# A change to a kernel

A Trainium2 kernel in Tile for eight cores. Each change is traced through the code before it is run; then its result is given, and at the end why.

## The inputs

From the reference program:

~~~python
kernel_name = 'mk_sandwich_d1_jaxref_r4_07a4d1'
~~~

The reference program's inputs, by name, type and shape, before any split over the cores:

~~~text
L0_attn_inputs: bfloat16 [4, 512, 1024]
L0_attn_conv_w: bfloat16 [3, 1024, 768]
L0_attn_conv_b: bfloat16 [768]
L0_attn_wq: bfloat16 [256, 16, 64]
L0_attn_bq: bfloat16 [16, 64]
L0_attn_wk: bfloat16 [256, 16, 64]
L0_attn_bk: bfloat16 [16, 64]
L0_attn_wv: bfloat16 [256, 16, 64]
L0_attn_bv: bfloat16 [16, 64]
L0_attn_wo: bfloat16 [16, 64, 256]
L0_attn_bo: bfloat16 [256]
L0_attn_proj_w: bfloat16 [256, 1024]
L0_attn_proj_b: bfloat16 [1024]
L0_ffn_A: bfloat16 [4, 16, 1024]
L0_ffn_B: bfloat16 [4, 1024, 16]
L0_ffn_Wr: bfloat16 [4, 1024]
~~~

## The kernel

This version passes the check below. Parts that the changes do not touch are left out, as marked.

~~~python
# ... lines 1 to 4 stand in the diff
from concourse import mybir
from concourse.libnrt import (
    PhysicalAddress,
    get_dma_mask_from_physical,
    logical_to_physical_core_id,
)
from concourse.masks import make_causal_mask, make_identity
BF = mybir.dt.bfloat16
H = mybir.dt.float16
F32 = mybir.dt.float32
ALU = mybir.AluOpType
ACT = mybir.ActivationFunctionType
AX = mybir.AxisListType
EPS = 1e-5
NODE = 128
CHIP = 8
def input_shard_spec():
    return {}
@functools.cache
def _route(phys, logical, node_id_4):
    base = logical - logical % CHIP
    pd = logical_to_physical_core_id(base, node_id_4, trn_type="TRN2")
    assert pd // CHIP == phys // CHIP
    mask = get_dma_mask_from_physical(phys, pd)
    pa = PhysicalAddress.from_phys(pd)
    return pa.rid, pa.pnc, mask, logical % CHIP
def kernel(tc, ins, outs):
    nc = tc.nc
    v, s, g, pe, sp = nc.vector, nc.scalar, nc.gpsimd, nc.tensor, nc.sync
    x_in = ins["L0_attn_inputs"].rearrange("b s d -> (b s) d")
    out = outs[0].rearrange("b s d -> (b s) d").rearrange("(r t p) d -> t p r d", r=8, t=2)
    from contextlib import ExitStack
    with ExitStack() as st:
        wp = st.enter_context(tc.sbuf_pool(name="w", bufs=1))
        ap = st.enter_context(tc.sbuf_pool(name="a", bufs=2))
        sm = st.enter_context(tc.sbuf_pool(name="s", bufs=4))
        pp = st.enter_context(tc.psum_pool(name="p", bufs=1))
        def ps(shape, dt=F32, tag="m"):
            return pp.tile(shape, dt, name=tag, tag=tag, bufs=1 if tag in ("cv", "v") else 2)
# ... lines 44 to 48 left out
        for tap in TAPS:
            for k0, n in ((0, 3), (3, 3), (6, 2)) if tap == 1 else ((0, 4), (4, 4)):
                w = wp.tile([128, n, 512], BF, name=f"cqk{tap}_{k0}")
# ... lines 52 to 54 left out
            w = wp.tile([128, 8, 256], BF, name=f"cv{tap}")
# ... lines 56 to 62 left out
        def load(pairs):
            for w, d in pairs:
                sp.dma_start(out=w[:], in_=d)
        s.dma_start(out=qk_chunks[0][0][:], in_=qk_chunks[0][1])
        s.preload_act_table_set("natural_log_exp_and_others")
        pid = sp.partition_id()
        par = pid % 2
        halo_row = (pid // 2) * 512 + 256 - par
        x_sb = []
        for t in range(2):
            xt = wp.tile([128, 1024], BF, name=f"x{t}")
            sp.dma_start(out=xt[:], in_=x_in[bass.ds(pid * 256 + t * 128, 128), :])
            x_sb.append(xt)
        load(qk_chunks[1:3])
        xh = wp.tile([1, 1024], BF, name="xh")
        sp.dma_start(out=xh[:], in_=x_in[bass.ds(halo_row, 1), :])
        msk_d = nc.inline_tensor(np.array([[0, 1], [1, 0]], dtype=ml_dtypes.bfloat16), name="halo_mask")
        hm = wp.tile([1, 2], BF, name="hm")
        sp.dma_start(out=hm[:], in_=msk_d[bass.ds(par, 1), :])
        load(qk_chunks[3:])
        AW = wp.tile([68, 1024], BF, name="AW")
        Bn = wp.tile([128, 4, 8, 16], BF, name="Bn")
        bias_rows = wp.tile([32, 128], BF, name="bias_rows")
        pb = wp.tile([1, 1024], BF, name="pb")
        wq, wk, wv = (wp.tile([128, 2, 1024], BF, name=nm) for nm in ("wq", "wk", "wv"))
        load([(w, ins[f"L0_attn_{nm}"].rearrange("(k p) h e -> p k (h e)", p=128))
              for w, nm in ((wq, "wq"), (wk, "wk"), (wv, "wv"))])
        load(v_chunks)
        pw = wp.tile([128, 2, 1024], BF, name="pw")
        sp.dma_start(out=AW[0:64, :], in_=ins["L0_ffn_A"].rearrange("e r f -> (e r) f"))
        sp.dma_start(out=pw[:], in_=ins["L0_attn_proj_w"].rearrange("(k p) d -> p k d", p=128))
        sp.dma_start(out=Bn[:], in_=ins["L0_ffn_B"].rearrange("e (p j) r -> p e j r", p=128))
        wo = wp.tile([128, 8, 256], BF, name="wo")
        sp.dma_start(
            out=wo[:],
            in_=ins["L0_attn_wo"].rearrange("h e w -> (h e) w").rearrange("(k p) w -> p k w", p=128),
        )
        warm = wp.tile([128, 512], BF, name="warm")
# ... lines 101 to 106 stand in the diff
        g.tensor_copy(out=identh[:], in_=ident[:])
        g.dma_start(out=bias_rows[0:6, :], in_=ins["L0_attn_conv_b"].rearrange("(a p) -> a p", p=128))
        r0 = 6
        for nm in ("bq", "bv"):
            g.dma_start(
                out=bias_rows[r0:r0 + 8, :],
                in_=ins[f"L0_attn_{nm}"].rearrange("h e -> (h e)").rearrange("(a p) -> a p", p=128),
            )
            r0 += 8
        g.dma_start(out=bias_rows[22:24, :], in_=ins["L0_attn_bo"].rearrange("(a p) -> a p", p=128))
        g.dma_start(out=bias_rows[24:32, :], in_=ins["L0_attn_proj_b"].rearrange("(a p) -> a p", p=128))
        g.dma_start(out=AW[64:68, :], in_=ins["L0_ffn_Wr"][:, :])
        g.dma_start(out=pb[:], in_=ins["L0_attn_proj_b"].rearrange("(a p) -> a p", a=1))
        cmask = wp.tile([128, 128], F32, name="cmask")
        make_causal_mask(nc, cmask[:], mask_val=-1e9)
        ones = wp.tile([1, 128], BF, name="ones")
        g.memset(ones[:], 1.0)
        low = wp.tile([128, 4, 4], F32, name="low")
        g.memset(low[:], 1.0)
        g.affine_select(out=low[:], in_=low[:], pattern=[[1, 4], [-1, 4]], compare_op=ALU.is_gt, fill=0.0, base=0,
                        channel_multiplier=0)
        def rstd_of(var_ap, p=128, scale=1.0):
            r = sm.tile([128, 1], F32, name="rstd", tag="rstd")
            ln = sm.tile([128, 1], F32, name="ln", tag="ln")
            s.activation(out=ln[:p], in_=var_ap, func=ACT.Ln, bias=eps_t[:p], scale=scale)
            s.activation(out=r[:p], in_=ln[:p], func=ACT.Exp, scale=-0.5)
            return r
        def stats(src, p=128):
            sts = sm.tile([128, 2, 6], F32, name="sts", tag="sts")
            for h in range(2):
                v.bn_stats(out=sts[:p, h, :], in_=src[h])
            mv = sm.tile([128, 2], F32, name="mv", tag="mv")
            v.bn_aggr(out=mv[:p], in_=sts[:p].rearrange("p a b -> p (a b)"))
            return mv
        xT = [wp.tile([128, 8, 130], H, name=f"xT{t}") for t in range(2)]
        cT = [[wp.tile([128, 2, 128], H, name=f"cT{t}_{c}") for c in range(3)] for t in range(2)]
        xr = [None] * 2
        vhs = []
        for t in range(2):
            vh = wp.tile([128, 16, 65], H, name=f"vh{t}")
            g.memset(vh[:, :, 64:65], 1.0)
            vhs.append(vh)
        AWT = wp.tile([128, 8, 69], H, name="AWT")
        g.memset(AWT[:, :, 68:69], 1.0)
        sts = [wp.tile([128, 2, 6], F32, name=f"xsts{t}") for t in range(2)]
        xn = [wp.tile([128, 1024], H, name=f"xn{t}") for t in range(2)]
        xmv = [wp.tile([128, 2], F32, name=f"xmv{t}") for t in range(2)]
        tps = [None] * 2
        wps = ps([128, 512])
# ... lines 156 to 158 left out
        def bn(t, h):
            v.bn_stats(out=sts[t][:, h, :], in_=x_sb[t][:, h * 512:(h + 1) * 512])
        def aggr(t):
            v.bn_aggr(out=xmv[t][:], in_=sts[t][:].rearrange("p a b -> p (a b)"))
            ln = wp.tile([128, 1], F32, name=f"xln{t}")
            xr[t] = wp.tile([128, 1], F32, name=f"xr{t}")
            s.activation(out=ln[:], in_=xmv[t][:, 1:2], func=ACT.Ln, bias=eps_t[:])
            s.activation(out=xr[t][:], in_=ln[:], func=ACT.Exp, scale=-0.5)
        def norm(t):
            v.tensor_scalar(out=xn[t][:], in0=x_sb[t][:], scalar1=xmv[t][:, 0:1], scalar2=xr[t][:], op0=ALU.subtract,
                            op1=ALU.mult)
            tps[t] = [ps([128, 4, 128], H, tag="sy"[t]) for _ in range(2)]
            for k in range(8):
                pe.transpose(tps[t][k // 4][:, k % 4, :], xn[t][:, k * 128:(k + 1) * 128], identh[:])
            s.copy(out=xT[t][:, 0:4, 1:129], in_=tps[t][0][:])
        def evac(t):
            v.tensor_copy(out=xT[t][:, 4:8, 1:129], in_=tps[t][1][:])
        def edge(src, dst, a, b):
            for h in range(2):
                v.tensor_copy(out=xT[dst][:, 4 * h:4 * h + 4, b:b + 1], in_=tps[src][h][:, :, a:a + 1])
        def conv_out(t, c, src):
            if c != 1:
                v.tensor_tensor(out=cT[t][c][:], in0=src, in1=cb[:, 2 * c:2 * c + 2].unsqueeze(2).to_broadcast([128, 2, 128]),
                                op=ALU.add)
            else:
                for j in range(2):
                    s.activation(out=cT[t][c][:, j, :], in_=src[:, j, :], func=ACT.Identity, bias=cb[:, 2 * c + j:2 * c + j + 1])
        c0 = [ps([128, 2, 128], tag=tag) for tag in ("cv", "v")]
        def conv0(lo, hi):
            for i in range(lo, hi):
                tap, k = order[i]
                for c in range(2):
                    for j in range(2):
                        pe.matmul(c0[c][:, j, :], lhsT=cweight(c, tap, k, j), rhs=xT[0][:, k, tap:tap + 128],
                                  start=i == 0 and j == 0, stop=i == 23, skip_group_check=True)
        def conv_rest():
            for t, c, tag in ((1, 0, "cv"), (0, 2, "v"), (1, 1, "cv"), (1, 2, "cv")):
                cp = ps([128, 2, 128], tag=tag)
                for j in range(2):
                    for i, (tap, k) in enumerate(order):
                        pe.matmul(cp[:, j, :], lhsT=cweight(c, tap, k, j), rhs=xT[t][:, k, tap:tap + 128],
# ... lines 200 to 203 left out
        filler = conv_rest()
        def fill(n):
            for _ in range(n):
                next(filler, None)
        heads = [[8 * (u // 2) + 2 * i + u % 2 for i in range(4)] for u in range(4)]
        qh = [wp.tile([128, 8, 128], H, name=f"qh{t}") for t in range(2)]
        kh = [wp.tile([128, 8, 128], H, name=f"kh{t}") for t in range(2)]
        o = [wp.tile([128, 16, 64], H, name=f"o{t}") for t in range(2)]
        oT = [wp.tile([128, 8, 128], H, name=f"oT{t}") for t in range(2)]
        S, nm, P, PT, sps, tpu = {}, {}, {}, {}, {}, {}
        def qk(t, c, w):
            for hh in range(2):
                hs = slice(4 * hh, 4 * hh + 4)
                pt = ps([128, 4, 128])
                for j in range(4):
                    h = 4 * hh + j
                    for k in range(2):
                        pe.matmul(pt[:, j, :], lhsT=w[:, k, h * 128:(h + 1) * 128], rhs=cT[t][c][:, k, :],
                                  start=k == 0, stop=k == 1)
                if c == 0:
                    v.scalar_tensor_tensor(out=qh[t][:, hs, :], in0=pt[:], scalar=0.125,
                                           in1=bq8[:, hs].unsqueeze(2).to_broadcast([128, 4, 128]),
                                           op0=ALU.mult, op1=ALU.add)
                else:
                    s.copy(out=kh[t][:, hs, :], in_=pt[:])
        def vproj(t):
            for n in range(2):
# ... lines 231 to 237 stand in the diff
            for i, h in enumerate(heads[u]):
                pe.matmul(sp_[:, i, :], lhsT=qh[t][rows, h // 2, :], rhs=kh[t][rows, h // 2, :], start=True, stop=True)
            sps[t, u] = sp_
        def rowmax(t, u):
            S[t, u] = ap.tile([128, 4, 128], F32, name="S", tag="S", bufs=3)
            mx = sm.tile([128, 4], F32, name="mx", tag="mx")
            nm[t, u] = sm.tile([128, 4], F32, name="nm", tag="nm")
            for i in range(4):
                v.tensor_tensor_reduce(out=S[t, u][:, i, :], in0=sps[t, u][:, i, :], in1=cmask[:], scale=1.0, scalar=-3e38,
                                       op0=ALU.add, op1=ALU.max, accum_out=mx[:, i:i + 1])
            v.tensor_scalar(out=nm[t, u][:], in0=mx[:], scalar1=-1.0, scalar2=None, op0=ALU.mult)
        def expo(t, u):
            P[t, u] = ap.tile([128, 4, 128], H, name="P", tag="P", bufs=3)
            for i in range(4):
                s.activation(out=P[t, u][:, i, :], in_=S[t, u][:, i, :], func=ACT.Exp, bias=nm[t, u][:, i:i + 1])
        def trans(t, u):
            tpu[t, u] = ps([128, 4, 128], H)
            for i in range(4):
                pe.transpose(tpu[t, u][:, i, :], P[t, u][:, i, :], identh[:])
        def pcopy(t, u, eng):
            PT[t, u] = wp.tile([128, 4, 128], H, name=f"PT{t}{u}")
            (s.copy if eng is s else v.tensor_copy)(out=PT[t, u][:], in_=tpu[t, u][:])
        def pv(t, u):
            op = ps([128, 4, 65], tag="vm"[t])
            for i, h in enumerate(heads[u]):
                pe.matmul(op[:, i, :], lhsT=PT[t, u][:, i, :], rhs=vhs[t][:, h, :], start=True, stop=True)
            rs = sm.tile([128, 4], F32, name="rs", tag="rs")
            v.reciprocal(out=rs[:].unsqueeze(2), in_=op[:, :, 64:65])
            h0 = 8 * (u // 2) + u % 2
            v.tensor_tensor(out=o[t][:, h0:h0 + 7:2, :], in0=op[:, :, 0:64],
                            in1=rs[:].unsqueeze(2).to_broadcast([128, 4, 64]), op=ALU.mult)
        def otrans(t, gq):
            tp = ps([128, 4, 128], H, tag="vm"[t])
            for i in range(4):
                h = 8 * gq + 2 * i
                pe.transpose(tp[:, i, :], o[t][:, h:h + 2, :].rearrange("p a b -> p (a b)"), identh[:])
            (s.copy if gq == 0 else v.tensor_copy)(out=oT[t][:, 4 * gq:4 * gq + 4, :], in_=tp[:])
        BT = wp.tile([64, 1024], H, name="BT")
        Bc = wp.tile([128, 8, 64], H, name="Bc")
        Ghi = wp.tile([64, 64], H, name="Ghi")
        Glo = wp.tile([64, 64], BF, name="Glo")
        mX = [wp.tile([128, 68], F32, name=f"mX{t}") for t in range(2)]
        pbA = wp.tile([1, 68], H, name="pbA")
        pbc = wp.tile([1, 1024], H, name="pbc")
        pwc = wp.tile([128, 2, 1024], H, name="pwc")
        PA = wp.tile([128, 2, 68], H, name="PA")
        bo2 = wp.tile([128, 2], F32, name="bo2")
        def prep_a():
            asum = wp.tile([68, 1], F32, name="asum")
            ajunk = wp.tile([68, 1024], BF, name="ajunk")
            s.activation(out=ajunk[:], in_=AW[:], func=ACT.Copy, accum_out=asum[:])
            amean = wp.tile([68, 1], F32, name="amean")
            v.tensor_scalar(out=amean[:], in0=asum[:], scalar1=1.0 / 1024, scalar2=None, op0=ALU.mult)
            AWc = wp.tile([68, 1024], H, name="AWc")
            v.tensor_scalar(out=AWc[:], in0=AW[:], scalar1=amean[:], scalar2=None, op0=ALU.subtract)
            awp = ps([128, 8, 68], H, tag="y")
# ... lines 294 to 307 stand in the diff
            v.tensor_copy(out=pbA[:], in_=pap[:, 0:68])
            pbm = wp.tile([1, 1], F32, name="pbm")
            v.tensor_scalar(out=pbm[:], in0=pap[:, 68:69], scalar1=1.0 / 1024, scalar2=None, op0=ALU.mult)
            v.tensor_scalar(out=pbc[:], in0=pb[:], scalar1=pbm[:], scalar2=None, op0=ALU.subtract)
        def prep_b():
            Bj = wp.tile([128, 8, 64], BF, name="Bj")
            g.tensor_copy(out=Bj[:].rearrange("p j (e r) -> p e j r", e=4), in_=Bn[:])
            btp = ps([64, 8, 128], BF, tag="y")
            for j in range(8):
                pe.transpose(btp[:, j, :], Bj[:, j, :], ident[:])
            BT0 = wp.tile([64, 1024], F32, name="BT0")
            bsum = wp.tile([64, 1], F32, name="bsum")
            s.activation(out=BT0[:].rearrange("r (p j) -> r j p", j=8), in_=btp[:], func=ACT.Identity, accum_out=bsum[:])
# ... lines 321 to 345 stand in the diff
            v.tensor_scalar(out=pwc[:, w, :], in0=pw[:, w, :], scalar1=pmean[:], scalar2=None, op0=ALU.subtract)
        def prep_o():
            b2 = ps([128, 2], tag="y")
            for w in range(2):
                for k in range(8):
# ... lines 351 to 356 stand in the diff
            bn(0, 1)
            aggr(0)
            bn(1, 0)
            norm(0)
            bn(1, 1)
            evac(0)
            warmup(3)
            aggr(1)
            conv0(0, 4)
            norm(1)
            edge(0, 1, 127, 0)
            conv0(4, 8)
            evac(1)
            edge(1, 0, 0, 129)
            hmv = stats([xh[:, 0:512], xh[:, 512:1024]], p=1)
            r = rstd_of(hmv[:1, 1:2], p=1)
            xhn = wp.tile([1, 1024], H, name="xhn")
            v.tensor_scalar(out=xhn[:], in0=xh[:], scalar1=hmv[:1, 0:1], scalar2=r[:1], op0=ALU.subtract, op1=ALU.mult)
            conv0(8, 16)
            hp = ps([128, 8, 2])
            for k in range(8):
                pe.matmul(hp[:, k, :], lhsT=xhn[:, k * 128:(k + 1) * 128], rhs=hm[:], start=True, stop=True)
            v.tensor_copy(out=xT[0][:, :, 0:1], in_=hp[:, :, 0:1])
            v.tensor_copy(out=xT[1][:, :, 129:130], in_=hp[:, :, 1:2])
            bp = ps([128, 32], BF)
            pe.transpose(bp[:], bias_rows[:], ident[:32, :32])
            biasT = wp.tile([128, 32], F32, name="biasT")
            v.tensor_copy(out=biasT[:], in_=bp[:])
            biasB = wp.tile([128, 32], BF, name="biasB")
            v.tensor_copy(out=biasB[:], in_=bp[:])
            cb, bvb, bo, pbT = biasT[:, 0:6], biasB[:, 14:22], biasT[:, 22:24], biasB[:, 24:32]
            bq8 = wp.tile([128, 8], F32, name="bq8")
            v.tensor_scalar(out=bq8[:], in0=biasT[:, 6:14], scalar1=0.125, scalar2=None, op0=ALU.mult)
# ... lines 390 to 553 stand in the diff
~~~

## The check

Each version is built for the chip and then run in the instruction-level simulator with its race detector on. The run must end, and the outputs must be finite and agree with the reference within bounds. A version can fail by a data race, a semaphore race, a deadlock, NaN or inf, wrong values, a read of memory that it has not written, or a refusal by the build. The simulator fills memory that was never written with NaN and refuses most reads of bytes that still belong to an earlier tile. Tile gives a tile its slot at its first write; tiles of one tag take their slots in the order in which the code first writes them, while other ready work may be reordered; a deadlock over slots is found when the kernel is built. The race detector takes semaphore waits and drains, with what follows from them, as order. Queue order serves between TensorE's matmuls and transposes, except in the row-tile case below; on another engine it does not order a compute instruction's write after an earlier compute instruction's read, whatever the distance. It also counts as data races, when nothing orders them, two engines on one PSUM bank and 32-partition quadrant, reads included; two matmuls from different row tiles of one tiling mode into one bank and quadrant; and two Pool instructions in which different Q7 cores both read or both write the same 16 partitions, the cores being counted from each operand's start partition. A wait on an engine's compute instruction covers its earlier compute instructions. Most reads of SBUF or PSUM bytes last written under another tensor's name are refused, padding included.

## Change 1, to the kernel above

~~~diff
--- before.py
+++ after.py
@@ -1,4 +1,5 @@
 import functools
+import math
 import ml_dtypes
 import numpy as np
 import concourse.bass as bass
@@ -101,6 +102,8 @@
         v.memset(warm[:], 0.0)
         eps_t = wp.tile([128, 1], F32, name="eps_t")
         v.memset(eps_t[:], EPS)
+        ln4_t = wp.tile([128, 1], F32, name="ln4_t")
+        v.memset(ln4_t[:], math.log(4.0))
         ident = wp.tile([128, 128], BF, name="ident")
         make_identity(nc, ident[:])
         identh = wp.tile([128, 128], H, name="identh")
@@ -231,7 +234,7 @@
                 pt = ps([128, 8, 64], tag="vm"[t])
                 for k in range(2):
                     pe.matmul(pt[:], lhsT=cT[t][2][:, k, :], rhs=wv[:, k, n * 512:(n + 1) * 512], start=k == 0, stop=k == 1)
-                s.copy(out=vhs[t][:, 8 * n:8 * n + 8, 0:64], in_=pt[:])
+                (s.copy if n == 0 else v.tensor_copy)(out=vhs[t][:, 8 * n:8 * n + 8, 0:64], in_=pt[:])
         def scores(t, u):
             rows = slice(64 * (u % 2), 64 * (u % 2) + 64)
             sp_ = ps([128, 4, 128], tag="s")
@@ -294,14 +297,14 @@
             for k in range(8):
                 pe.transpose(awp[:, k, :], AWc[:, k * 128:(k + 1) * 128], identh[:68, :68])
             v.tensor_copy(out=AWT[:, :, 0:68], in_=awp[:])
-        def prep_x():
-            for t in range(2):
-                xs = wp.tile([128, 1], F32, name=f"xs{t}")
-                v.reciprocal(out=xs[:], in_=xr[t][:])
-                xp = ps([128, 68], tag="y")
-                for k in range(8):
-                    pe.matmul(xp[:], lhsT=xT[t][:, k, 1:129], rhs=AWT[:, k, 0:68], start=k == 0, stop=k == 7)
-                v.tensor_scalar(out=mX[t][:], in0=xp[:], scalar1=xs[:], scalar2=None, op0=ALU.mult)
+        def prep_x(t):
+            xs = wp.tile([128, 1], F32, name=f"xs{t}")
+            v.reciprocal(out=xs[:], in_=xr[t][:])
+            xp = ps([128, 68], tag="y")
+            for k in range(8):
+                pe.matmul(xp[:], lhsT=xT[t][:, k, 1:129], rhs=AWT[:, k, 0:68], start=k == 0, stop=k == 7)
+            v.tensor_scalar(out=mX[t][:], in0=xp[:], scalar1=xs[:], scalar2=None, op0=ALU.mult)
+        def prep_p():
             pap = ps([1, 69], tag="y")
             for k in range(8):
                 pe.matmul(pap[:], lhsT=pbT[:, k:k + 1], rhs=AWT[:, k, :], start=k == 0, stop=k == 7)
@@ -321,25 +324,27 @@
             bmean = wp.tile([64, 1], F32, name="bmean")
             v.tensor_scalar(out=bmean[:], in0=bsum[:], scalar1=1.0 / 1024, scalar2=None, op0=ALU.mult)
             v.tensor_scalar(out=BT[:], in0=BT0[:], scalar1=bmean[:], scalar2=None, op0=ALU.subtract)
-        def prep_g():
+        def prep_g1():
             bcp = ps([128, 8, 64], H, tag="y")
             for j in range(8):
                 pe.transpose(bcp[:, j, :], BT[:, j * 128:(j + 1) * 128], identh[:64, :64])
             s.copy(out=Bc[:], in_=bcp[:])
+        def prep_g2():
             gp = ps([64, 64], tag="y")
             for j in range(8):
                 pe.matmul(gp[:], lhsT=Bc[:, j, :], rhs=Bc[:, j, :], start=j == 0, stop=j == 7)
             v.tensor_copy(out=Ghi[:], in_=gp[:])
             v.tensor_tensor(out=Glo[:], in0=gp[:], in1=Ghi[:], op=ALU.subtract)
-        def prep_w(w):
+        pwT = [wp.tile([128, 8, 128], BF, name=f"pwT{w}") for w in range(2)]
+        def prep_w1(w):
             tp = ps([128, 8, 128], BF, tag="y")
             for k in range(8):
                 pe.transpose(tp[:, k, :], pw[:, w, k * 128:(k + 1) * 128], ident[:])
-            pwT = ap.tile([128, 8, 128], BF, name="pwT", tag="pwT")
-            s.copy(out=pwT[:], in_=tp[:])
+            s.copy(out=pwT[w][:], in_=tp[:])
+        def prep_w2(w):
             pp_ = ps([128, 69], tag="y")
             for k in range(8):
-                pe.matmul(pp_[:], lhsT=pwT[:, k, :], rhs=AWT[:, k, :], start=k == 0, stop=k == 7)
+                pe.matmul(pp_[:], lhsT=pwT[w][:, k, :], rhs=AWT[:, k, :], start=k == 0, stop=k == 7)
             pmean = wp.tile([128, 1], F32, name=f"pmean{w}")
             v.tensor_scalar(out=pmean[:], in0=pp_[:, 68:69], scalar1=1.0 / 1024, scalar2=None, op0=ALU.mult)
             v.tensor_copy(out=PA[:, w, :], in_=pp_[:, 0:68])
@@ -351,6 +356,133 @@
                     pe.matmul(b2[:, w:w + 1], lhsT=wo[:, k, w * 128:(w + 1) * 128], rhs=bvb[:, k:k + 1], start=k == 0,
                               stop=k == 7)
             v.tensor_tensor(out=bo2[:], in0=b2[:], in1=bo, op=ALU.add)
+        recv = [wp.tile([128, 4, 8, 256], BF, name=f"recv{t}") for t in range(2)]
+        coll = tc.collective(replica_groups=[list(range(8))], shared_outs=[r_[:] for r_ in recv], sems=8)
+        cc = st.enter_context(coll)
+        T = [{} for _ in range(2)]
+        def small(t, name, n):
+            T[t][name] = sm.tile([128, n], F32, name=name, tag=name)
+            return T[t][name]
+        def out_proj(t):
+            o2 = T[t]["o2"] = ap.tile([128, 2, 128], H, name="o2", tag="o2")
+            o2p = ps([128, 2, 128], tag=("v", "cv")[t])
+            for w in range(2):
+                for k in range(8):
+                    pe.matmul(o2p[:, w, :], lhsT=wo[:, k, w * 128:(w + 1) * 128], rhs=oT[t][:, k, :], start=k == 0, stop=k == 7)
+            v.tensor_tensor(out=o2[:], in0=o2p[:], in1=bo2[:].unsqueeze(2).to_broadcast([128, 2, 128]), op=ALU.add)
+        def bias_y(t):
+            T[t]["yp"] = [ps([128, 512], tag="ys"[t]) for _ in range(2)]
+            for n in range(2):
+                pe.matmul(T[t]["yp"][n][:], lhsT=ones[:], rhs=pbc[:, n * 512:(n + 1) * 512], start=True, stop=False)
+        def proj(t):
+            o2, yp = T[t]["o2"], T[t]["yp"]
+            for n in range(2):
+                for k in range(2):
+                    pe.matmul(yp[n][:], lhsT=o2[:, k, :], rhs=pwc[:, k, n * 512:(n + 1) * 512], start=False, stop=k == 1)
+            mp = T[t]["mp"] = ps([128, 68], tag=("v", "cv")[t])
+            pe.matmul(mp[:], lhsT=ones[:], rhs=pbA[:], start=True, stop=False)
+            for k in range(2):
+                pe.matmul(mp[:], lhsT=o2[:, k, :], rhs=PA[:, k, :], start=False, stop=k == 1)
+        def y_stats(t):
+            yp = T[t]["yp"]
+            sq, c2, sqe = small(t, "sq", 2), small(t, "c2", 2), small(t, "sqe", 1)
+            for n in range(2):
+                junk = ap.tile([128, 512], BF, name="junk", tag="junk")
+                s.activation(out=junk[:], in_=yp[n][:], func=ACT.Square, scale=1.0 / 32, accum_out=sq[:, n:n + 1])
+                m = 1 - n
+                junk2 = ap.tile([128, 512], BF, name="junk2", tag="junk2")
+                v.tensor_tensor_reduce(out=junk2[:], in0=yp[m][:], in1=x_sb[t][:, m * 512:(m + 1) * 512], scale=2.0 / 1024,
+                                       scalar=0.0 if n == 0 else c2[:, 0:1], op0=ALU.mult, op1=ALU.add,
+                                       accum_out=c2[:, n:n + 1])
+                if n == 0:
+                    s.activation(out=sqe[:], in_=sq[:, 0:1], func=ACT.Identity, bias=eps_t[:])
+            r, ln = small(t, "r", 1), small(t, "ln", 1)
+            s.activation(out=ln[:], in_=sq[:, 1:2], func=ACT.Ln, bias=sqe[:])
+            s.activation(out=r[:], in_=ln[:], func=ACT.Exp, scale=-0.5)
+            vy = small(t, "vy", 1)
+            v.tensor_tensor(out=vy[:], in0=sq[:, 0:1], in1=sq[:, 1:2], op=ALU.add)
+        def yr(t, n):
+            x1 = T[t].setdefault("x1", None) or T[t].__setitem__("x1", ap.tile([128, 1024], H, name="x1", tag="x1")) or T[t]["x1"]
+            yr_ = ap.tile([128, 512], H, name="yr", tag="yr")
+            cs = slice(n * 512, (n + 1) * 512)
+            s.activation(out=yr_[:], in_=T[t]["yp"][n][:], func=ACT.Copy, scale=T[t]["r"][:])
+            g.tensor_tensor(out=x1[:, cs], in0=yr_[:], in1=x_sb[t][:, cs], op=ALU.add)
+        def logits(t):
+            r, vy, c2 = T[t]["r"], T[t]["vy"], T[t]["c2"]
+            m2 = small(t, "m2", 68)
+            v.scalar_tensor_tensor(out=m2[:], in0=T[t]["mp"][:], scalar=r[:], in1=mX[t][:], op0=ALU.mult, op1=ALU.add)
+            t1, v1 = small(t, "t1", 1), small(t, "v1", 1)
+            v.scalar_tensor_tensor(out=t1[:], in0=vy[:], scalar=r[:], in1=c2[:, 1:2], op0=ALU.mult, op1=ALU.add)
+            nmx, d = small(t, "nmx", 1), small(t, "d", 4)
+            v.tensor_reduce(out=nmx[:], in_=m2[:, 64:68], axis=AX.X, op=ALU.max, negate=True)
+            v.scalar_tensor_tensor(out=v1[:], in0=t1[:], scalar=r[:], in1=xmv[t][:, 1:2], op0=ALU.mult, op1=ALU.add)
+            v.tensor_scalar(out=d[:], in0=m2[:, 64:68], scalar1=nmx[:], scalar2=0.25, op0=ALU.add, op1=ALU.mult)
+            lg = m2[:, 64:68]
+            lj = lg.unsqueeze(1).to_broadcast([128, 4, 4])
+            le = lg.unsqueeze(2).to_broadcast([128, 4, 4])
+            gt = sm.tile([128, 4, 4], F32, name="gt", tag="gt")
+            eq = sm.tile([128, 4, 4], F32, name="eq", tag="eq")
+            rank = small(t, "rank", 4)
+            g.tensor_tensor(out=eq[:], in0=lj, in1=le, op=ALU.is_equal)
+            g.tensor_tensor(out=eq[:], in0=eq[:], in1=low[:], op=ALU.mult)
+            g.tensor_tensor(out=gt[:], in0=lj, in1=le, op=ALU.is_gt)
+            g.tensor_tensor(out=gt[:], in0=gt[:], in1=eq[:], op=ALU.add)
+            g.tensor_tensor(out=gt[:, :, 0:2], in0=gt[:, :, 0:2], in1=gt[:, :, 2:4], op=ALU.add)
+            g.tensor_tensor(out=rank[:], in0=gt[:, :, 0], in1=gt[:, :, 1], op=ALU.add)
+        def gate_exp(t):
+            ln1, r4, ex = small(t, "ln1", 1), small(t, "r4", 1), small(t, "ex", 4)
+            s.activation(out=ln1[:], in_=T[t]["v1"][:], func=ACT.Ln, bias=eps_t[:])
+            s.activation(out=r4[:], in_=ln1[:], func=ACT.Exp, scale=-0.5, bias=ln4_t[:])
+            s.activation(out=ex[:], in_=T[t]["d"][:], func=ACT.Exp, scale=r4[:])
+        def gate(t):
+            gs, ge, rg, sc = small(t, "gs", 1), small(t, "ge", 4), small(t, "rg", 1), small(t, "sc", 1)
+            v.scalar_tensor_tensor(out=ge[:], in0=T[t]["rank"][:], scalar=1.5, in1=T[t]["ex"][:], op0=ALU.is_lt, op1=ALU.mult,
+                                   accum_out=gs[:])
+            v.tensor_tensor(out=sc[:], in0=T[t]["r4"][:], in1=gs[:], op=ALU.divide)
+            mg = T[t]["mg"] = sm.tile([128, 4, 16], H, name="mg", tag="mg")
+            v.scalar_tensor_tensor(out=mg[:], in0=T[t]["m2"][:, 0:64].rearrange("p (e r) -> p e r", e=4), scalar=sc[:],
+                                   in1=ge[:].unsqueeze(2).to_broadcast([128, 4, 16]), op0=ALU.mult, op1=ALU.mult)
+            mtp = ps([64, 128], H, tag=("v", "cv")[t])
+            pe.transpose(mtp[:], mg[:].rearrange("p e r -> p (e r)"), identh[:])
+            mgT = T[t]["mgT"] = sm.tile([64, 128], H, name="mgT", tag="mgT")
+            s.copy(out=mgT[:], in_=mtp[:])
+        def delta(t):
+            mgT = T[t]["mgT"]
+            qp = ps([128, 64], tag=("v", "cv")[t])
+            pe.matmul(qp[:], lhsT=mgT[:], rhs=Ghi[:], start=True, stop=False)
+            pe.matmul(qp[:], lhsT=mgT[:], rhs=Glo[:], start=False, stop=True)
+            dp = T[t]["dp"] = [ps([128, 512], tag="ys"[t]) for _ in range(2)]
+            for n in range(2):
+                pe.matmul(dp[n][:], lhsT=mgT[:], rhs=BT[:, n * 512:(n + 1) * 512], start=True, stop=True)
+            vd, ln2, rd = small(t, "vd", 1), small(t, "ln2", 1), small(t, "rd", 1)
+            junk3 = sm.tile([128, 64], BF, name="junk3", tag="junk3")
+            v.tensor_tensor_reduce(out=junk3[:], in0=qp[:], in1=T[t]["mg"][:].rearrange("p e r -> p (e r)"), scale=1.0 / 1024,
+                                   scalar=0.0, op0=ALU.mult, op1=ALU.add, accum_out=vd[:])
+            s.activation(out=ln2[:], in_=vd[:], func=ACT.Ln, bias=eps_t[:])
+            s.activation(out=rd[:], in_=ln2[:], func=ACT.Exp, scale=-0.5)
+        def final(t):
+            for n in range(2):
+                cs = slice(n * 512, (n + 1) * 512)
+                fin = ap.tile([128, 512], BF, name=f"fin{n}", tag=f"fin{n}")
+                v.scalar_tensor_tensor(out=fin[:], in0=T[t]["dp"][n][:], scalar=T[t]["rd"][:], in1=T[t]["x1"][:, cs], op0=ALU.mult,
+                                       op1=ALU.add)
+                send(t, n, fin)
+        def send(t, n, fin):
+            for arm in tc.SwitchCoreId([mybir.EngineType.Pool], n=4 * NODE):
+                rid, pnc, mask, rank_ = _route(arm.pa.phys, arm.logical, arm.node_id_4)
+                for q in range(2):
+                    cc.remote_dma(recv[t][:, 2 * n + q, rank_, :], fin[:, q * 256:(q + 1) * 256],
+                                  remote_sem=cc.sems[4 * t + 2 * n + q], pid=pnc, routing_id=rid, dma_engine_mask=mask)
+                if rank_ == 0:
+                    total = 0
+                    for c in range(8):
+                        pc = logical_to_physical_core_id(arm.logical + c, arm.node_id_4, trn_type="TRN2")
+                        total += bin(_route(pc, arm.logical + c, arm.node_id_4)[2]).count("1")
+                    for q in range(2):
+                        cc.wait_inc(cc.sems[4 * t + 2 * n + q], total, acquire=[recv[t][:, 2 * n + q]])
+            for q in range(2):
+                c = (2 * n + q) * 256
+                sp.dma_start(out=out[t][:, :, c:c + 256], in_=recv[t][:, 2 * n + q], cond=pid == 0)
         with tc.manual_schedule(engines={mybir.EngineType.PE, mybir.EngineType.Activation, mybir.EngineType.DVE}):
             warmup(17)
             bn(0, 0)
@@ -390,164 +522,113 @@
             conv0(16, 24)
             for c in range(2):
                 conv_out(0, c, c0[c][:])
-            def softmax_units(t, gaps, extra):
-                scores(t, 0)
-                rowmax(t, 0)
-                scores(t, 1)
-                expo(t, 0)
-                rowmax(t, 1)
-                expo(t, 1)
-                fill(gaps[0])
-                for u in range(4):
-                    trans(t, u)
-                    if u < 2:
-                        scores(t, u + 2)
-                        rowmax(t, u + 2)
-                    pcopy(t, u, s if u % 2 == 0 else v)
-                    if u < 2:
-                        expo(t, u + 2)
-                    extra[u]()
-                    fill(gaps[1 + u])
-            nop = lambda: None
             fill(9)
             qk(0, 0, wq)
             fill(8)
             qk(0, 1, wk)
             fill(9)
-            softmax_units(0, (26, 14, 14, 14, 2), [nop] * 4)
-            fill(4)
-        recv = [wp.tile([128, 4, 8, 256], BF, name=f"recv{t}") for t in range(2)]
-        coll = tc.collective(replica_groups=[list(range(8))], shared_outs=[r_[:] for r_ in recv], sems=8)
-        cc = st.enter_context(coll)
-        def rest(t, oT):
-            o2 = ap.tile([128, 2, 128], H, name="o2", tag="o2")
-            o2p = ps([128, 2, 128], tag=("v", "cv")[t])
-            for o in range(2):
-                for k in range(8):
-                    pe.matmul(o2p[:, o, :], lhsT=wo[:, k, o * 128:(o + 1) * 128], rhs=oT[:, k, :], start=k == 0, stop=k == 7)
-            v.tensor_tensor(out=o2[:], in0=o2p[:], in1=bo2[:].unsqueeze(2).to_broadcast([128, 2, 128]), op=ALU.add)
-            yp = [ps([128, 512], tag="ys"[t]) for _ in range(2)]
-            sq = sm.tile([128, 2], F32, name="sq", tag="sq")
-            c2 = sm.tile([128, 2], F32, name="c2", tag="c2")
-            for n in range(2):
-                cs = slice(n * 512, (n + 1) * 512)
-                pe.matmul(yp[n][:], lhsT=ones[:], rhs=pbc[:, cs], start=True, stop=False)
-                for k in range(2):
-                    pe.matmul(yp[n][:], lhsT=o2[:, k, :], rhs=pwc[:, k, cs], start=False, stop=k == 1)
-            for n in range(2):
-                junk = ap.tile([128, 512], BF, name="junk", tag="junk")
-                s.activation(out=junk[:], in_=yp[n][:], func=ACT.Square, scale=1.0 / 32, accum_out=sq[:, n:n + 1])
-                m = 1 - n
-                junk2 = ap.tile([128, 512], BF, name="junk2", tag="junk2")
-                v.tensor_tensor_reduce(out=junk2[:], in0=yp[m][:], in1=x_sb[t][:, m * 512:(m + 1) * 512], scale=2.0 / 1024,
-                                       scalar=0.0 if n == 0 else c2[:, 0:1], op0=ALU.mult, op1=ALU.add,
-                                       accum_out=c2[:, n:n + 1])
-            mp = ps([128, 68], tag=("v", "cv")[t])
-            pe.matmul(mp[:], lhsT=ones[:], rhs=pbA[:], start=True, stop=False)
-            for k in range(2):
-                pe.matmul(mp[:], lhsT=o2[:, k, :], rhs=PA[:, k, :], start=False, stop=k == 1)
-            vy = sm.tile([128, 1], F32, name="vy", tag="vy")
-            v.tensor_tensor(out=vy[:], in0=sq[:, 0:1], in1=sq[:, 1:2], op=ALU.add)
-            r = rstd_of(vy[:])
-            t1 = sm.tile([128, 1], F32, name="t1", tag="t1")
-            v.scalar_tensor_tensor(out=t1[:], in0=vy[:], scalar=r[:], in1=c2[:, 1:2], op0=ALU.mult, op1=ALU.add)
-            v1 = sm.tile([128, 1], F32, name="v1", tag="v1")
-            v.scalar_tensor_tensor(out=v1[:], in0=t1[:], scalar=r[:], in1=xmv[t][:, 1:2], op0=ALU.mult, op1=ALU.add)
-            r2 = rstd_of(v1[:])
-            m2 = sm.tile([128, 68], F32, name="m2", tag="m2")
-            v.scalar_tensor_tensor(out=m2[:], in0=mp[:], scalar=r[:], in1=mX[t][:], op0=ALU.mult, op1=ALU.add)
-            lg = m2[:, 64:68]
-            nmx = sm.tile([128, 1], F32, name="nmx", tag="nmx")
-            v.tensor_reduce(out=nmx[:], in_=lg, axis=AX.X, op=ALU.max, negate=True)
-            d = sm.tile([128, 4], F32, name="d", tag="d")
-            v.tensor_scalar(out=d[:], in0=lg, scalar1=nmx[:], scalar2=None, op0=ALU.add)
-            ex = sm.tile([128, 4], F32, name="ex", tag="ex")
-            s.activation(out=ex[:], in_=d[:], func=ACT.Exp, scale=r2[:])
-            lj = lg.unsqueeze(1).to_broadcast([128, 4, 4])
-            le = lg.unsqueeze(2).to_broadcast([128, 4, 4])
-            gt = sm.tile([128, 4, 4], F32, name="gt", tag="gt")
-            v.tensor_tensor(out=gt[:], in0=lj, in1=le, op=ALU.is_gt)
-            eq = sm.tile([128, 4, 4], F32, name="eq", tag="eq")
-            v.tensor_tensor(out=eq[:], in0=lj, in1=le, op=ALU.is_equal)
-            v.tensor_tensor(out=eq[:], in0=eq[:], in1=low[:], op=ALU.mult)
-            v.tensor_tensor(out=gt[:], in0=gt[:], in1=eq[:], op=ALU.add)
-            rank = sm.tile([128, 4], F32, name="rank", tag="rank")
-            v.reduce_sum(out=rank[:], in_=gt[:], axis=AX.X)
-            r4 = sm.tile([128, 1], F32, name="r4", tag="r4")
-            v.tensor_scalar(out=r4[:], in0=r2[:], scalar1=4.0, scalar2=None, op0=ALU.mult)
-            gs = sm.tile([128, 1], F32, name="gs", tag="gs")
-            ge = sm.tile([128, 4], F32, name="ge", tag="ge")
-            v.scalar_tensor_tensor(out=ge[:], in0=rank[:], scalar=1.5, in1=ex[:], op0=ALU.is_lt, op1=ALU.mult, accum_out=gs[:])
-            rg = sm.tile([128, 1], F32, name="rg", tag="rg")
-            v.reciprocal(out=rg[:], in_=gs[:])
-            gate = sm.tile([128, 4], F32, name="gate", tag="gate")
-            v.tensor_scalar(out=gate[:], in0=ge[:], scalar1=rg[:], scalar2=r4[:], op0=ALU.mult, op1=ALU.mult)
-            mg = sm.tile([128, 4, 16], H, name="mg", tag="mg")
-            v.tensor_tensor(out=mg[:], in0=m2[:, 0:64].rearrange("p (e r) -> p e r", e=4),
-                            in1=gate[:].unsqueeze(2).to_broadcast([128, 4, 16]), op=ALU.mult)
-            x1 = ap.tile([128, 1024], H, name="x1", tag="x1")
-            yr = ap.tile([128, 512], H, name="yr", tag="yr")
-            s.activation(out=yr[:], in_=yp[0][:], func=ACT.Copy, scale=r[:])
-            g.tensor_tensor(out=x1[:, 0:512], in0=yr[:], in1=x_sb[t][:, 0:512], op=ALU.add)
-            mtp = ps([64, 128], H, tag=("v", "cv")[t])
-            pe.transpose(mtp[:], mg[:].rearrange("p e r -> p (e r)"), identh[:])
-            mgT = sm.tile([64, 128], H, name="mgT", tag="mgT")
-            s.copy(out=mgT[:], in_=mtp[:])
-            v.scalar_tensor_tensor(out=x1[:, 512:1024], in0=yp[1][:], scalar=r[:], in1=x_sb[t][:, 512:1024], op0=ALU.mult,
-                                   op1=ALU.add)
-            qp = ps([128, 64], tag=("v", "cv")[t])
-            pe.matmul(qp[:], lhsT=mgT[:], rhs=Ghi[:], start=True, stop=False)
-            pe.matmul(qp[:], lhsT=mgT[:], rhs=Glo[:], start=False, stop=True)
-            dp = [ps([128, 512], tag="ys"[t]) for _ in range(2)]
-            for n in range(2):
-                pe.matmul(dp[n][:], lhsT=mgT[:], rhs=BT[:, n * 512:(n + 1) * 512], start=True, stop=True)
-            vd = sm.tile([128, 1], F32, name="vd", tag="vd")
-            junk3 = sm.tile([128, 64], BF, name="junk3", tag="junk3")
-            v.tensor_tensor_reduce(out=junk3[:], in0=qp[:], in1=mg[:].rearrange("p e r -> p (e r)"), scale=1.0 / 1024, scalar=0.0,
-                                   op0=ALU.mult, op1=ALU.add, accum_out=vd[:])
-            rd = rstd_of(vd[:])
-            for n in range(2):
-                cs = slice(n * 512, (n + 1) * 512)
-                fin = ap.tile([128, 512], BF, name=f"fin{n}", tag=f"fin{n}")
-                v.scalar_tensor_tensor(out=fin[:], in0=dp[n][:], scalar=rd[:], in1=x1[:, cs], op0=ALU.mult, op1=ALU.add)
-                send(t, n, fin)
-        def send(t, n, fin):
-            for arm in tc.SwitchCoreId([mybir.EngineType.Pool], n=4 * NODE):
-                rid, pnc, mask, rank_ = _route(arm.pa.phys, arm.logical, arm.node_id_4)
-                for q in range(2):
-                    cc.remote_dma(recv[t][:, 2 * n + q, rank_, :], fin[:, q * 256:(q + 1) * 256],
-                                  remote_sem=cc.sems[4 * t + 2 * n + q], pid=pnc, routing_id=rid, dma_engine_mask=mask)
-                if rank_ == 0:
-                    total = 0
-                    for c in range(8):
-                        pc = logical_to_physical_core_id(arm.logical + c, arm.node_id_4, trn_type="TRN2")
-                        total += bin(_route(pc, arm.logical + c, arm.node_id_4)[2]).count("1")
-                    for q in range(2):
-                        cc.wait_inc(cc.sems[4 * t + 2 * n + q], total, acquire=[recv[t][:, 2 * n + q]])
-            for q in range(2):
-                c = (2 * n + q) * 256
-                sp.dma_start(out=out[t][:, :, c:c + 256], in_=recv[t][:, 2 * n + q], cond=pid == 0)
-        vproj(0)
-        for u in range(4):
-            pv(0, u)
-            if u % 2:
-                otrans(0, u // 2)
-        fill(47)
-        qk(1, 0, wq)
-        qk(1, 1, wk)
-        softmax_units(1, (0, 0, 0, 0, 0), [nop] * 4)
-        prep_a()
-        prep_x()
-        prep_w(0)
-        prep_w(1)
-        prep_o()
-        prep_b()
-        prep_g()
-        fill(1000)
-        vproj(1)
-        rest(0, oT[0])
-        for u in range(4):
-            pv(1, u)
-            if u % 2:
-                otrans(1, u // 2)
-        rest(1, oT[1])
+            scores(0, 0)
+            rowmax(0, 0)
+            scores(0, 1)
+            expo(0, 0)
+            rowmax(0, 1)
+            expo(0, 1)
+            fill(26)
+            trans(0, 0)
+            scores(0, 2)
+            rowmax(0, 2)
+            pcopy(0, 0, s)
+            expo(0, 2)
+            fill(14)
+            trans(0, 1)
+            scores(0, 3)
+            pcopy(0, 1, v)
+            rowmax(0, 3)
+            expo(0, 3)
+            prep_a()
+            fill(14)
+            trans(0, 2)
+            pcopy(0, 2, s)
+            fill(8)
+            prep_w1(0)
+            fill(8)
+            trans(0, 3)
+            pcopy(0, 3, v)
+            fill(2)
+            prep_w1(1)
+            prep_x(0)
+            vproj(0)
+            prep_x(1)
+            fill(6)
+            prep_p()
+            fill(6)
+            pv(0, 0)
+            prep_w2(0)
+            prep_b()
+            pv(0, 1)
+            fill(10)
+            pv(0, 2)
+            prep_w2(1)
+            otrans(0, 0)
+            fill(6)
+            pv(0, 3)
+            prep_g1()
+            fill(20)
+            otrans(0, 1)
+            prep_o()
+            prep_g2()
+            fill(2)
+            qk(1, 0, wq)
+            bias_y(0)
+            out_proj(0)
+            qk(1, 1, wk)
+            scores(1, 0)
+            rowmax(1, 0)
+            scores(1, 1)
+            expo(1, 0)
+            proj(0)
+            rowmax(1, 1)
+            y_stats(0)
+            expo(1, 1)
+            fill(12)
+            logits(0)
+            trans(1, 0)
+            scores(1, 2)
+            gate_exp(0)
+            pcopy(1, 0, s)
+            rowmax(1, 2)
+            expo(1, 2)
+            yr(0, 0)
+            yr(0, 1)
+            fill(14)
+            gate(0)
+            trans(1, 1)
+            scores(1, 3)
+            pcopy(1, 1, v)
+            rowmax(1, 3)
+            fill(6)
+            delta(0)
+            expo(1, 3)
+            fill(14)
+            trans(1, 2)
+            pcopy(1, 2, s)
+            fill(100)
+            final(0)
+            trans(1, 3)
+            vproj(1)
+            pcopy(1, 3, v)
+            for u in range(4):
+                pv(1, u)
+                if u % 2:
+                    otrans(1, u // 2)
+            bias_y(1)
+            out_proj(1)
+            proj(1)
+            y_stats(1)
+            logits(1)
+            gate_exp(1)
+            yr(1, 0)
+            yr(1, 1)
+            gate(1)
+            delta(1)
+            final(1)
~~~

### Trace

1. The hunks in order.
- Import of `math`.
- New `ln4_t` [128,1] F32 in `wp`, set by `v.memset`.
- `vproj`: the n=1 evacuation moves to VectorE.
- `prep_x(t)` is split from `prep_p`, `prep_g1` from `prep_g2`, `prep_w1` from `prep_w2`; `pwT` becomes two `wp` tiles.
- `recv`, the collective, and `rest` cut into `out_proj`, `bias_y`, `proj`, `y_stats`, `yr`, `logits`, `gate_exp`, `gate`, `delta`, `final`, all defined before the manual schedule. The rank work moves to Pool.
- The whole body now lies inside `manual_schedule`, interleaved with `fill`. PSUM tags: m, s, y with 2 slots each, cv and v with 1, so 8 banks.

2. Conv generator counts. Lines 200 to 203 are left out. `for j in range(2)` over 24 entries gives 48 matmuls a conv, and the old counts fit one yield per matmul: 9+8+9+26+14+14+14+2+4 = 100 before the old `vproj(0)`, and 147 before the old `qk(1, 1, wk)`. New: 26, 52, 66, 80, 88, 96, 98 before `vproj(0)`. Conv (0,2) is second and needs 96. 98 suffices. Next come 104, 110, 120, 126, 146, 148 before `qk(1, 0, wq)`; cT[1][1] needs 144. Then 160, 174, 180, 194 and `fill(100)` before `vproj(1)`; cT[1][2] needs 192. On that count each read has its writer traced earlier.

3. Does the open conv hold a slot that another tile needs? Conv (1,2) holds cv from step 145 to 192. In that span t=0 work picks `("v", "cv")[t]` = v. The first t=1 user of cv is `out_proj(1)`, after `fill(100)`. Tag v: conv (0,2) is evacuated at 96, then come two `vproj(0)` tiles, four `pv`, two `otrans`, `o2p`, `mp`, `mtp` and `qp`. Each is read before the next is written; `mp` lives from `proj(0)` to `m2` in `logits(0)`, with no v tile between. One slot is enough.

4. Tag y. `awp`, two `tp`, two `xp`, `pap`, `pp_`, `btp`, `pp_`, `bcp`, `b2`, `gp` are each evacuated inside their own function. `bias_y(0)` then takes both slots until `yr(0, 1)`. Between those calls stand `out_proj`, `qk`, `scores`, `trans`, `proj`, which use v, m, s, m, v. `dp` in `delta(0)` follows `yr(0, 1)`. No y tile is asked for while both are held.

5. Tag s. `scores(0,2)` follows `rowmax(0,0)`, `scores(0,3)` follows `rowmax(0,1)`, `scores(1,0)` and `scores(1,1)` follow `rowmax(0,2)` and `rowmax(0,3)`. `scores(1,2)` follows `rowmax(1,0)`, and `scores(1,3)` follows `rowmax(1,1)`. `bias_y(1)` takes both after `rowmax(1,3)`. The row tiles at partitions 0 and 64 meet in a bank only after a VectorE read, whose dependency orders the later TensorE write.

6. Tag m. Every `trans` is followed by its `pcopy` before another m tile, except at the end: `trans(1, 3)`, `vproj(1)`, `pcopy(1, 3, v)`. Can the manual order close a cycle? tpu(1,3) holds slot A until `pcopy`. `vproj` n=0 takes B, freed by `s.copy`. n=1 needs a slot; were it forced to A, its matmul would wait for `pcopy`, which stands on VectorE behind the new `v.tensor_copy` of n=1. That would be a deadlock. Slots come from a free pool at first write, and B is free once the n=0 `s.copy` is done, a ScalarE instruction that waits for nothing later. So n=1 takes B, and VectorE reaches `pcopy`. It closes on slot choice alone, with no spare slot.

7. SBUF rings. S has 3: S(0,3) needs `expo(0,0)`, and S(1,3) needs `expo(1,0)`, both earlier. P has 3: P(0,3) needs `trans(0,0)`, and P(1,3) needs `trans(1,0)`; earlier too. `mx`, `nm` have 4. The `small` tags see one tile per t, and the shared "ln" tag has its readers next to its writers. `rg` is allocated and never written, so it never takes a slot. `pwT` merely moves 4 KiB from one pool to another, and `recv` is unchanged; growth is a few small tiles.

8. First writes of the moved reads. `prep_a` gives AWT before `prep_x(0)`, `prep_p`, `prep_w2`. `prep_b` gives BT before `prep_g1`, and Bc precedes `prep_g2`. `pbc` and `pbA` come from `prep_p`; PA and `pwc` for both w precede `proj(0)`; `bo2` precedes `out_proj(0)`. `otrans(0,0)` reads heads 0 to 7, which `pv(0,0)` and `pv(0,1)` wrote; `otrans(0,1)` follows `pv(0,3)`. vhs columns 0:64 are written by two engines over disjoint heads, and column 64 by the memset.

9. `yr` and its chained `or`: for n=0 `setdefault` stores None, `__setitem__` returns None, and the last term yields the tile. For n=1 `setdefault` returns that tile, taken as truthy, so both halves land in one x1. `final` reads both after both Pool adds.

10. Algebra. ln = Ln(sq1 + sq0 + eps), as before. r4 = exp(-0.5·ln1 + ln 4) = 4·rstd; d carries 0.25, so d·r4 = (lg − max)·rstd. sc = r4/gs and mg = m2·sc·ge equal the old gate product. Rank: gt[:, :, 0:2] plus gt[:, :, 2:4], then columns 0 and 1 added, sums four terms. The x1 second half now passes through H first, as the first half did.

11. Operands. Pool reads m2, low, gt, eq, yr, x_sb, all SBUF, and all start at partition 0, so each Q7 core stays on its 16 partitions. The Trainium skill does not list comparisons among Pool's elementwise operations; `affine_select` with `is_gt` is a different instruction, so some doubt remains. In `y_stats` ScalarE and VectorE start on different yp banks; their swap at n=1 is a same-bank pair, which the per-bank tracking serializes.

12. Could rank 0's Pool wait in `send(0, n)` block the second half for ever? Other cores send their t=0 data without needing rank 0's later Pool work, and the eight semaphores are distinct by `4 * t + 2 * n + q`. The wait ends when all arms have sent. Entering the collective earlier changes no index.

13. `bias_y` opens its group with `start=True, stop=False`, long before `proj` continues it. The PSUM page clears has_written bits per bank and quadrant; no other tile enters those banks meanwhile, so the partial sum survives.

14. Forecast: nothing found fails on the printed lines. The riskiest access is the n=1 tile of `vproj(1)` in tag m, closed by `s.copy` freeing the n=0 slot; Pool comparisons and the sends inside the manual schedule are lesser doubts. A pass is expected.

Verdict before the run: it passes the check (chance of passing: 73 in 100).

### Result

The version was refused by the build.

~~~text
AssertionError: tensor_tensor on nc.gpsimd: is_equal with in0 dt.float32, in1 dt.float32 and out dt.float32 has no Pool-engine datapath: with a floating-point out the Pool engine runs only pow, or add, subtract and mult on floating-point inputs (neuron-cc: NCC_IBIR766 "the Pool engine only supports pow/add/subtract/mult for float TensorTensor", or NCC_IXCG966 / NCC_IXCG083 when in0 is a 32- or 64-bit integer); use nc.vector.tensor_tensor
~~~

## Trying a fix

Step 11 doubted this: Pool has no datapath for `is_equal` with dt.float32 inputs and output, only pow, add, subtract and mult. The `eq` comparison in `logits` stops the build; the `is_gt` into `gt` breaks the same rule. Both can go to VectorE; the mult and adds may stay.

~~~diff
--- before.py
+++ after.py
@@ -424,7 +424,7 @@
             eq = sm.tile([128, 4, 4], F32, name="eq", tag="eq")
             rank = small(t, "rank", 4)
-            g.tensor_tensor(out=eq[:], in0=lj, in1=le, op=ALU.is_equal)
+            v.tensor_tensor(out=eq[:], in0=lj, in1=le, op=ALU.is_equal)
             g.tensor_tensor(out=eq[:], in0=eq[:], in1=low[:], op=ALU.mult)
-            g.tensor_tensor(out=gt[:], in0=lj, in1=le, op=ALU.is_gt)
+            v.tensor_tensor(out=gt[:], in0=lj, in1=le, op=ALU.is_gt)
             g.tensor_tensor(out=gt[:], in0=gt[:], in1=eq[:], op=ALU.add)
             g.tensor_tensor(out=gt[:, :, 0:2], in0=gt[:, :, 0:2], in1=gt[:, :, 2:4], op=ALU.add)
~~~

The two comparisons take the engine that the kernel used for them before change 1, and Pool keeps one mult and three adds on float32. No tile or slot is added, and `m2` stands earlier on VectorE, so no cycle arises. The refusal may have hidden another fault: the `divide` in `gate`, the unwritten `rg`, tag m around `vproj(1)`, or the sends inside the manual schedule. Those keep the chance short of certain. Chance of passing: 72 in 100.

The patched version stopped with an error in the simulator.

~~~text
concourse.bass_interp.WorkerFailure: Worker process crashed during simulation: 1 (exit code 1), 2 (exit code 1), 3 (exit code 1), 4 (exit code 1), 5 (exit code 1), 6 (exit code 1), 7 (exit code 1), 8 (exit code 1)
Worker 1 raised NotImplementedError: DVE TensorTensor wait:S[DVE_88]>=113 out=[dt.float32@sc_1142_set:[[1, 128], [1, 1]]] in=[dt.float32@r4_1098_set:[[1, 128], [1, 1]], dt.float32@gs_1139_set:[[1, 128], [1, 1]]] op=AluOpType.divide  update:S[DVE_88]++1 layer=timed_kernel: divide has no VectorE implementation on trn2 (neuron-cc rejects it); use GpSimd
(The other workers' errors are in this exception's `raised`, and on stderr.)
~~~

### A second try, on top of the first

The first fault is gone: the build accepted the moved comparisons, and a second fault that it hid now shows. Worker 1's message names a DVE TensorTensor with output `sc`, inputs `r4` and `gs`, all dt.float32, and op divide, which has no VectorE implementation on trn2. That is the line of change 1 in `gate` that computes `sc` with `op=ALU.divide`. The message points to GpSimd, but the first refusal listed only pow, add, subtract and mult there for a floating-point output. The old code took `v.reciprocal` of `gs` into `rg` and multiplied. A repair has to supply r4/gs without divide. `gate` still allocates `rg` [128,1] and never writes it, so a reciprocal into `rg` and a mult into `sc` serve. No other printed line uses divide.

~~~diff
--- before.py
+++ after.py
@@ -439,5 +439,6 @@
             v.scalar_tensor_tensor(out=ge[:], in0=T[t]["rank"][:], scalar=1.5, in1=T[t]["ex"][:], op0=ALU.is_lt, op1=ALU.mult,
                                    accum_out=gs[:])
-            v.tensor_tensor(out=sc[:], in0=T[t]["r4"][:], in1=gs[:], op=ALU.divide)
+            v.reciprocal(out=rg[:], in_=gs[:])
+            v.tensor_tensor(out=sc[:], in0=T[t]["r4"][:], in1=rg[:], op=ALU.mult)
             mg = T[t]["mg"] = sm.tile([128, 4, 16], H, name="mg", tag="mg")
             v.scalar_tensor_tensor(out=mg[:], in0=T[t]["m2"][:, 0:64].rearrange("p (e r) -> p e r", e=4), scalar=sc[:],
~~~

Both operations already run on VectorE elsewhere in the kernel. `gs` is at least the exponential of the top logit's zero difference, so it is near one or above and the reciprocal is finite. `rg` now takes one of its 4 slots, with one tile per t. The build passed, so no slot deadlock stands; what stays open is, among others, a race or a wrong value in the parts after `gate`, such as `delta` and the sends. Chance of passing: 85 in 100.

The patched version passed the check.

The run confirms both cures together; only the first fault's hunks also met a run alone, which got past that refusal. It shows nothing of a chip, where the patched version was not run. The patch cures both faults and adds no extra wait beyond its data dependencies. It gives up the two comparisons on Pool and the single division; the mult and three adds of the rank stay there. No printed line needs the same mending.

## Why change 1 failed

The deciding rule is about the operation, its dtypes and the engine together: with a floating-point output, Pool's `tensor_tensor` takes arithmetic of a short list and no comparison. The refusal states it. Before the change both comparisons in `rest` were issued on `v`, outside that rule.

The second fault has its own rule: on trn2 VectorE has no division in this instruction. The run's error states it, and the build had not stopped the version over it. Before the change `v.reciprocal(out=rg[:], in_=gs[:])` and a product stood in its place.

On a chip. The build refuses this version, so no program exists and nothing reaches a chip.

The trace in hindsight. Step 11 went wrong. It reached the right place, but checked memory space and start partition and left the operation as "some doubt remains". The printed code showed `is_equal` and `is_gt` on F32 views given to `g`, and the diff showed both lines removed from `v`. The message states the exact set of Pool operations for this `tensor_tensor`, and only a reader who knew that set could be certain beforehand; the open doubt still deserved more weight than the "lesser doubts" of step 14.

Step 10 passed over `op=ALU.divide` as algebra, without asking whether VectorE's `tensor_tensor` takes it. It was the second fault, which the first run of a patch brought out.

Step 6 named a possible slot deadlock and closed it; the patched version keeps those lines and passed.

Step 12 reached a harmless conclusion from a false premise: there is no Pool wait for the arrivals in `send`. `cc.wait_inc` as written here only declares that the semaphore will gain a count and holds no engine; this core's later accesses to the `recv` slices named in `acquire=` wait for that count.

To carry over. When a change moves a `tensor_tensor` to another engine or gives it a new operation, check each line's operation together with its dtypes on that engine: by these messages, a floating-point output on Pool allows pow, or add, subtract and mult on floating-point inputs, and no comparisons, and VectorE on trn2 has no divide.
